# A change to a kernel

A Trainium2 kernel in Tile for eight cores. Each change is traced through the code before it is run; then its result is given, and at the end why.

## The inputs

From the reference program:

~~~python
kernel_name = 'mk_seq_preln_d1_jaxref_r8_f909ba'
_drawn_inputs = setup_float32
def setup_float32(seed: int=0):
    np.random.seed(seed)
    _w = jnp.asarray
    def _L0_attn_setup():
        import jax, jax.numpy as jnp
        import numpy as np
        D_MODEL = 128
        N_HEADS = 16
        D_K = D_MODEL // N_HEADS
        B, S = (4, 256)
        key = jax.random.key(0)
        ks = jax.random.split(key, 9)
        sc = 1.0 / np.sqrt(D_MODEL)
        return {'x': jax.random.normal(ks[0], (B, S, D_MODEL), dtype=jnp.float32), 'Wq': jax.random.normal(ks[1], (D_MODEL, D_MODEL), dtype=jnp.float32) * sc, 'bq': jax.random.normal(ks[2], (D_MODEL,), dtype=jnp.float32) * 0.02, 'Wk': jax.random.normal(ks[3], (D_MODEL, D_MODEL), dtype=jnp.float32) * sc, 'bk': jax.random.normal(ks[4], (D_MODEL,), dtype=jnp.float32) * 0.02, 'Wv': jax.random.normal(ks[5], (D_MODEL, D_MODEL), dtype=jnp.float32) * sc, 'bv': jax.random.normal(ks[6], (D_MODEL,), dtype=jnp.float32) * 0.02, 'Wo': jax.random.normal(ks[7], (D_MODEL, D_MODEL), dtype=jnp.float32) * sc, 'bo': jax.random.normal(ks[8], (D_MODEL,), dtype=jnp.float32) * 0.02}
    _L0_attn_in = _L0_attn_setup()
    def _L0_ffn_setup():
        import jax, jax.numpy as jnp
        import numpy as np
        B, S, D, F, E = (8, 128, 128, 512, 8)
        EPS = 1e-05
        key = jax.random.key(0)
        ks = jax.random.split(key, 4)
        s = 0.02
        return {'input_features': jax.random.normal(ks[0], (B, S, D), jnp.float32), 'centroids': jax.random.normal(ks[1], (E, D), jnp.float32) * 0.1, 'ln_g': jnp.ones((E, D), jnp.float32), 'ln_b': jnp.zeros((E, D), jnp.float32), 'w1': jax.random.normal(ks[2], (E, D, F), jnp.float32) * s, 'b1': jnp.zeros((E, F), jnp.float32), 'w2': jax.random.normal(ks[3], (E, F, D), jnp.float32) * s, 'b2': jnp.zeros((E, D), jnp.float32)}
    _L0_ffn_in = _L0_ffn_setup()
    _d = {'L0_attn_x': _L0_attn_in['x'], 'L0_attn_Wq': _L0_attn_in['Wq'], 'L0_attn_bq': _L0_attn_in['bq'], 'L0_attn_Wk': _L0_attn_in['Wk'], 'L0_attn_bk': _L0_attn_in['bk'], 'L0_attn_Wv': _L0_attn_in['Wv'], 'L0_attn_bv': _L0_attn_in['bv'], 'L0_attn_Wo': _L0_attn_in['Wo'], 'L0_attn_bo': _L0_attn_in['bo'], 'L0_ffn_centroids': _L0_ffn_in['centroids'], 'L0_ffn_ln_g': _L0_ffn_in['ln_g'], 'L0_ffn_ln_b': _L0_ffn_in['ln_b'], 'L0_ffn_w1': _L0_ffn_in['w1'], 'L0_ffn_b1': _L0_ffn_in['b1'], 'L0_ffn_w2': _L0_ffn_in['w2'], 'L0_ffn_b2': _L0_ffn_in['b2']}
    _x0 = _d['L0_attn_x']
    _d['L0_attn_x'] = jax.random.normal(jax.random.fold_in(jax.random.key(0), 1), (4, 1024, 128), dtype=_x0.dtype)
    del _x0
    return _d
def setup_float32(seed=0):
    import zlib
    import numpy as np
    out = dict(_drawn_inputs(seed))
    spreads = {'L0_ffn_ln_g': (1.0, 0.6),
     'L0_ffn_ln_b': (0.0, 2.0),
     'L0_ffn_b1': (0.0, 0.638),
     'L0_ffn_b2': (0.0, 0.1)}
    factors = {'L0_attn_bq': 21.886, 'L0_attn_bk': 64.0}
    for name, (base, spread) in spreads.items():
        noise = np.random.default_rng([zlib.crc32(name.encode()), seed]).standard_normal(out[name].shape)
        drawn = base * np.exp(spread * noise) if base else spread * noise
        out[name] = jnp.asarray(drawn.astype(out[name].dtype))
    for name, factor in factors.items():
        out[name] = (out[name] * factor).astype(out[name].dtype)
    return out
def setup_inputs():
    return {k: jnp.asarray(v).astype(jnp.bfloat16) for k, v in setup_float32(0).items()}
~~~

## The kernel

This version passes the check below.

~~~python
import math
from concourse import mybir
import concourse.bass as bass
from concourse.masks import make_identity
F32 = mybir.dt.float32
BF = mybir.dt.bfloat16
AF = mybir.ActivationFunctionType
OP = mybir.AluOpType
ET = mybir.EngineType
AX = mybir.AxisListType
EPS = 1e-5
NE = 8
BOUND = 64.0
AVG2 = 0.007826805114746094
ONES2 = 1.0019378662109375
def input_shard_spec():
    return {"L0_attn_x": (("core_a", "core_b"), None, None)}
def kernel(tc, ins, outs):
    nc = tc.nc
    out = outs[0]
    x_in = ins["L0_attn_x"]
    with (
        tc.sbuf_pool(name="cst", bufs=1) as cst,
        tc.sbuf_pool(name="pp", bufs=14) as pp,
        tc.sbuf_pool(name="wk", bufs=2) as wk,
        tc.psum_pool(name="ms", bufs=2) as msp,
    ):
        scm = tc.psum_pool(name="sc", bufs=3)
        scp = scm.__enter__()
        C = lambda shape, dt, name: cst.tile(shape, dt, name=name)
        xt = C([128, 2, 2, 2, 128], BF, "xt")
        xtf = xt[:].rearrange("p a h i d -> p (a h i) d")
        xq = C([128, 2, 2, 128], BF, "xq")
        wraw = {n: C([128, 128], BF, "raw" + n) for n in ("Wq", "Wk", "Wv")}
        brow = C([1, 2, 16, 32], BF, "brow")
        bvb = C([128, 16, 8], BF, "bvb")
        wqp = C([128, 16, 32], BF, "wqp")
        wkp = C([128, 16, 32], BF, "wkp")
        zz = C([128, 512], BF, "zz")
        epst = C([128, 1], F32, "epst")
        eps2 = C([128, 1], F32, "eps2")
        mhalf = C([128, 4], F32, "mhalf")
        inve = C([128, 1], F32, "inve")
        one1 = C([1, 128], BF, "one1")
        ident = C([128, 128], BF, "ident")
        vaug = C([128, 8, 16, 32], BF, "vaug")
        wop = C([128, 4, 128], BF, "wop")
        gbc = C([128, 128], BF, "gbc")
        b1r = C([128, 512], BF, "b1r")
        avg = C([128, 128], BF, "avg")
        w1 = C([128, NE, 512], BF, "w1")
        w2 = C([128, 4, NE, 128], BF, "w2")
        b2bc = C([128, NE, 128], BF, "b2bc")
        iota8 = C([128, 8], F32, "iota8")
        identf = C([128, 128], F32, "identf")
        ident3 = C([128, 128], BF, "ident3")
        lastr = C([128, 1], F32, "lastr")
        selc = C([128, 8, 128], BF, "selc")
        mln = C([128, NE, 128], BF, "mln")
        w1p = C([128, NE, 512], BF, "w1p")
        gT = C([128, 72], F32, "gT")
        gTb = C([128, 8], BF, "gTb")
        xT = C([128, 1024], BF, "xT")
        QT = C([128, 4, 512], BF, "QT")
        KT = C([128, 4, 1024], BF, "KT")
        KTi = KT[:].rearrange("p g (a n) -> p (g a) n", a=2)
        QTi = QT[:].rearrange("p g (t n) -> p (g t) n", t=4)
        Pd = C([128, 4, 4, 512], BF, "Pd")
        bcol = C([128, 8], F32, "bcol")
        xnb = [C([128, 128], BF, f"xnb{i}") for i in range(2)]
        xbt = C([128, 128], BF, "xbt")
        sq = C([128, 4, 1536], BF, "sq")
        blk = C([128, 4], BF, "blk")
        nm2 = C([128, 2], BF, "nm2")
        flag = C([1, 1], mybir.dt.int32, "flag")
        st = C([128, 8, 6], F32, "st")
        mv = C([128, 8, 2], F32, "mv")
        rstd = C([128, 8], F32, "rstd")
        nmr = C([128, 8], F32, "nmr")
        xh = C([128, 8, 128], BF, "xh")
        with tc.manual_schedule():
            half_pe = nc.tensor.partition_id() % 2
            xv = x_in[0].rearrange("(h p a i) d -> a p h (i d)", h=2, a=2, i=2)
            for a in range(2):
                nc.sync.dma_start(out=xt[:, a].rearrange("p h i d -> p h (i d)"), in_=xv[a])
            for n in ("Wk", "Wq"):
                nc.scalar.dma_start(out=wraw[n][:], in_=ins["L0_attn_" + n][:, :])
            nc.scalar.preload_act_table_set("natural_log_exp_and_others")
            nc.vector.memset(zz[:].bitcast(F32), 0.0)
            nc.vector.memset(brow[:].bitcast(F32), 0.0)
            nc.vector.memset(brow[:, 1, :, 8:9], 1.0)
            nc.sync.dma_start(out=brow[:, 1, :, 0:8], in_=ins["L0_attn_bk"][:].rearrange("(o h d) -> o h d", o=1, d=8))
            nc.sync.dma_start(out=brow[:, 0, :, 0:8], in_=ins["L0_attn_bq"][:].rearrange("(o h d) -> o h d", o=1, d=8))
            nc.sync.dma_start(out=wraw["Wv"][:], in_=ins["L0_attn_Wv"][:, :])
            nc.sync.dma_start(out=bvb[:].rearrange("p h d -> p (h d)"), in_=ins["L0_attn_bv"][:].partition_broadcast(128))
            make_identity(nc, ident[:])
            nc.gpsimd.memset(one1[:], 1.0)
            nc.gpsimd.memset(gbc[:], 0.0)
            nc.gpsimd.memset(b1r[:].bitcast(F32), 0.0)
            nc.gpsimd.memset(avg[:].bitcast(F32), AVG2)
            nc.sync.dma_start(out=gbc[0:8, :], in_=ins["L0_ffn_ln_g"][:, :])
            nc.sync.dma_start(out=gbc[32:40, :], in_=ins["L0_ffn_ln_b"][:, :])
            nc.sync.dma_start(out=gbc[64:72, :], in_=ins["L0_ffn_centroids"][:, :])
            nc.sync.dma_start(out=b1r[0:8, :], in_=ins["L0_ffn_b1"][:, :])
            for e in range(0, NE, 2):
                nc.sync.dma_start(out=w1[:, e:e + 2, :], in_=ins["L0_ffn_w1"][e:e + 2, :, :].rearrange("e d f -> d e f"))
            nc.gpsimd.memset(wop[:], 0.0)
            for j in range(4):
                nc.sync.dma_start(
                    out=wop[32 * j:32 * j + 8, :, :],
                    in_=ins["L0_attn_Wo"][:, :].rearrange("(g j d) m -> j d g m", g=4, j=4)[j],
                )
            nc.sync.dma_start(out=wop[8:9, 0, :], in_=ins["L0_attn_bo"][:].rearrange("(o m) -> o m", o=1))
            nc.sync.dma_start(out=b2bc[:].rearrange("p e m -> p (e m)"), in_=ins["L0_ffn_b2"][:, :].rearrange("e m -> (e m)").partition_broadcast(128))
            for f in range(4):
                nc.sync.dma_start(out=w2[:, f], in_=ins["L0_ffn_w2"][:, f * 128:(f + 1) * 128, :].rearrange("e f m -> f e m"))
            nc.gpsimd.memset(vaug[:].bitcast(F32), ONES2)
            nc.gpsimd.memset(mhalf[:], -0.5)
            nc.gpsimd.memset(inve[:], math.exp(-1.0))
            nc.gpsimd.tensor_copy(lastr[:], ident[:, 127:128])
            nc.gpsimd.tensor_scalar(ident3[:], ident[:], lastr[:], None, op0=OP.subtract)
            nc.gpsimd.memset(ident3[:, 127:128], 0.0)
            nc.gpsimd.memset(selc[:].bitcast(F32), 0.0)
            nc.gpsimd.tensor_copy(selc[:, :, 127:128].rearrange("k e o -> k (e o)"), ident[:, 0:8])
            nc.gpsimd.tensor_copy(identf[:], ident[:])
            nc.gpsimd.iota(iota8[:], pattern=[[1, 8]], base=0, channel_multiplier=0, allow_small_or_imprecise_dtypes=True)
            for i in range(2):
                nc.gpsimd.memset(xnb[i][:, 127:128], 1.0)
            nc.gpsimd.memset(blk[:], 0.0)
            for j in range(4):
                nc.gpsimd.memset(blk[32 * j:32 * j + 32, j:j + 1], 1.0)
            half_pool = nc.gpsimd.partition_id() % 2
            nc.gpsimd.tensor_copy(xq[:], xt[:, :, bass.ds(half_pool, 1), :, :].rearrange("p a h i d -> p a (h i) d"))
            nc.vector.memset(epst[:], EPS)
            nc.vector.memset(eps2[:], EPS * EPS)
            nc.vector.memset(wkp[:].bitcast(F32), 0.0)
            nc.vector.memset(wqp[:].bitcast(F32), 0.0)
            nc.vector.memset(xbt[:], 1.0)
            def prep_w(dst, n):
                nc.vector.tensor_copy(dst[:, :, 0:8], wraw[n][:].rearrange("p (h d) -> p h d", d=8))
            def stats(i):
                nc.vector.bn_stats(st[:, i, :], xtf[:, i, :])
            def aggr(i):
                nc.vector.bn_aggr(mv[:, i, :], st[:, i, :])
            def norm(i):
                nc.vector.tensor_scalar(xh[:, i, :], xtf[:, i, :], mv[:, i, 0:1], rstd[:, i:i + 1], op0=OP.subtract, op1=OP.mult)
            warm = msp.tile([128, 512], F32, tag="m", name="warm")
            def spin(n, w=512, warm=warm):
                for _ in range(n):
                    nc.tensor.matmul(warm[:, 0:w], zz[:, 0:128], zz[:, 0:w], start=True, stop=True, skip_group_check=True)
            bp = msp.tile([128, 8], F32, tag="m", name="bp")
            spin(10)
            prep_w(wkp, "Wk")
            stats(0)
            stats(1)
            aggr(0)
            stats(2)
            aggr(1)
            stats(3)
            aggr(2)
            aggr(3)
            nc.scalar.activation(rstd[:, 0:4], mv[:, 0:4, 1], AF.Ln, bias=epst[:])
            nc.scalar.activation(rstd[:, 0:4], rstd[:, 0:4], AF.Exp, scale=-0.5)
            prep_w(wqp, "Wq")
            stats(4)
            stats(5)
            nc.vector.scalar_tensor_tensor(nmr[:, 3:4], mv[:, 3:4, 0], -1.0, rstd[:, 3:4], op0=OP.mult, op1=OP.mult)
            for i in range(3):
                norm(i)
            nc.scalar.activation(xh[:, 3, :], xtf[:, 3, :], AF.Identity, scale=rstd[:, 3:4], bias=nmr[:, 3:4])
            tps = [scp.tile([128, 256], BF, tag="s", name="tp") for _ in range(2)]
            for i in range(4):
                nc.tensor.transpose(tps[i // 2][:, (i % 2) * 128:(i % 2 + 1) * 128], xh[:, i, :], ident[:])
            for i in range(8):
                nc.tensor.matmul(bp[:, i:i + 1], brow[:].rearrange("o a h d -> o (a h d)")[:, i * 128:(i + 1) * 128], one1[:, 0:1], start=(i == 0), stop=True, skip_group_check=True)
            spin(2)
            stats(6)
            nc.vector.tensor_copy(xT[:, 0:256], tps[0][:])
            nc.scalar.copy(xT[:, 256:512], tps[1][:])
            nc.vector.tensor_copy(bcol[:], bp[:])
            stats(7)
            for i in range(4, 8):
                aggr(i)
            nc.scalar.activation(rstd[:, 4:8], mv[:, 4:8, 1], AF.Ln, bias=epst[:])
            nc.scalar.activation(rstd[:, 4:8], rstd[:, 4:8], AF.Exp, scale=-0.5)
            wqf = wqp[:].rearrange("p h d -> p (h d)")
            wkf = wkp[:].rearrange("p h d -> p (h d)")
            xTv = xT[:].rearrange("p (a h n) -> p a h n", a=2, h=2)
            def bias_add(dst, src, b):
                nc.vector.tensor_scalar(dst, src, b, None, op0=OP.add)
            def mm_q(t):
                ps = msp.tile([128, 4, 128], F32, tag="m", name="qps")
                for g in range(4):
                    nc.tensor.matmul(ps[:, g, :], wqf[:, g * 128:(g + 1) * 128], xTv[:, t // 2, bass.ds(half_pe, 1), (t % 2) * 128:(t % 2 + 1) * 128], start=True, stop=True)
                return ps
            def add_q(ps, t, g0):
                nc.vector.tensor_tensor(QT[:, g0:4, t * 128:(t + 1) * 128], ps[:, g0:4, :], bcol[:, g0:4].unsqueeze(2).to_broadcast([128, 4 - g0, 128]), op=OP.add)
            qps = mm_q(0)
            kpp = []
            for i in range(2):
                kps = scp.tile([128, 256], F32, tag="s", name="kps")
                nc.tensor.matmul(kps[:], wkf[:, 0:128], xT[:, i * 256:(i + 1) * 256], start=True, stop=True)
                kpp.append(kps)
            bias_add(QT[:, 0, 0:128], qps[:, 0], bcol[:, 0:1])
            bias_add(KT[:, 0, 0:256], kpp[0][:], bcol[:, 4:5])
            nc.scalar.activation(KT[:, 0, 256:512], kpp[1][:], AF.Identity, bias=bcol[:, 4:5])
            kps1 = msp.tile([128, 512], F32, tag="m", name="kps1")
            nc.tensor.matmul(kps1[:], wkf[:, 128:256], xT[:, 0:512], start=True, stop=True)
            add_q(qps, 0, 1)
            bias_add(KT[:, 1, 0:512], kps1[:], bcol[:, 5:6])
        def proj_q(t):
            add_q(mm_q(t), t, 0)
        def proj_k(g, a):
            ps = msp.tile([128, 512], F32, tag="m", name="kps")
            nc.tensor.matmul(ps[:], wkf[:, g * 128:(g + 1) * 128], xT[:, a * 512:(a + 1) * 512], start=True, stop=True)
            bias_add(KT[:, g, a * 512:(a + 1) * 512], ps[:], bcol[:, 4 + g:5 + g])
        def ln_c():
            for i in range(4, 8):
                norm(i)
            tp = msp.tile([128, 512], BF, tag="m", name="tp")
            for i in range(4):
                nc.tensor.transpose(tp[:, i * 128:(i + 1) * 128], xh[:, 4 + i, :], ident[:])
            nc.vector.tensor_copy(xT[:, 512:1024], tp[:])
        def proj_v(a):
            ps = msp.tile([128, 4, 16, 8], F32, tag="m", name="vps")
            for i in range(4):
                nc.tensor.matmul(ps[:, i].rearrange("p h d -> p (h d)"), xT[:, (a * 4 + i) * 128:(a * 4 + i + 1) * 128], wraw["Wv"][:], start=True, stop=True)
            nc.vector.tensor_tensor(
                vaug[:, a * 4:a * 4 + 4, :, 0:8], ps[:],
                bvb[:].unsqueeze(1).to_broadcast([128, 4, 16, 8]), op=OP.add)
        sc_scale = 1.0 / math.sqrt(8.0)
        order = [(0, g, a) for a in range(2) for g in range(4)]
        order += [(t, g, a) for t in range(1, 4) for g in range(4) for a in range(2)]
        P = {}
        def at_g(ap, g):
            if isinstance(g, int):
                return ap[:, g]
            return ap[:, bass.ds(g, 1)].rearrange("p o n -> p (o n)")
        def score_mm(t, g, a, ss=None):
            if ss is None:
                ss = [scp.tile([128, 2, 512], F32, tag="s", name="s") for _ in range(2)]
            for u in range(4):
                for j in range(4):
                    kt = a * 4 + u
                    nc.tensor.matmul(
                        ss[j // 2][:, j % 2, u * 128:(u + 1) * 128],
                        KT[32 * j:32 * j + 32, g, kt * 128:(kt + 1) * 128],
                        QT[32 * j:32 * j + 32, g, t * 128:(t + 1) * 128],
                        start=True, stop=True,
                    )
            return ss
        def score_exp(ss, dst=None):
            if dst is None:
                dst = [pp.tile([128, 2, 512], BF, tag="p", name="p") for _ in range(2)]
            for s, p in zip(ss, dst):
                nc.scalar.activation(p[:], s[:], AF.Exp, scale=sc_scale)
            return dst
        obs = {}
        cur = {}
        def pv_half(t, g, a, ps=None, v=None):
            if a == 0:
                cur["o"] = msp.tile([128, 128], F32, tag="m", name="o")
            o = cur["o"]
            if ps is None:
                ps = P[(t, g, a)]
            for u in range(4):
                for j in range(4):
                    nc.tensor.matmul(
                        o[32 * j:32 * j + 32, :], vaug[:, a * 4 + u, 4 * g + j, :] if v is None else v[:, a * 4 + u, j, :],
                        ps[j // 2][:, j % 2, u * 128:(u + 1) * 128],
                        start=(a == 0 and u == 0), stop=(a == 1 and u == 3),
                    )
            if a == 1:
                attn_norm(t, g, o[:])
        def pv(t, g):
            pv_half(t, g, 0)
            pv_half(t, g, 1)
        def attn_norm(t, g, o):
            if t not in obs:
                obs[t] = wk.tile([128, 4, 128], BF, tag="ob", name="ob")
            ot = wk.tile([128, 4, 32], F32, tag="ot", name="ot")
            nc.vector.transpose(ot[:].rearrange("p a d -> p (a d)"), o)
            rc = wk.tile([128, 4], F32, tag="rc", name="rc")
            nc.vector.reciprocal(rc[:], ot[:, :, 8])
            on = wk.tile([128, 4, 32], BF, tag="on", name="on")
            nc.vector.tensor_tensor(on[:], ot[:], rc[:].unsqueeze(2).to_broadcast([128, 4, 32]), op=OP.mult)
            nc.vector.transpose(at_g(obs[t][:], g), on[:].rearrange("p a d -> p (a d)"))
        def sq_k(g, a):
            nc.gpsimd.tensor_tensor(sq[:, g, 512 + a * 512:1024 + a * 512], KT[:, g, a * 512:(a + 1) * 512], KT[:, g, a * 512:(a + 1) * 512], op=OP.mult)
        def sq_q(g):
            (nc.gpsimd if g < 2 else nc.vector).tensor_tensor(sq[:, g, 0:512], QT[:, g, :], QT[:, g, :], op=OP.mult)
        def norms_mm():
            ps = msp.tile([128, 48, 4], F32, tag="m", name="nps")
            for i in range(12):
                for g in range(4):
                    nc.tensor.matmul(ps[:, 4 * i + g, :], sq[:, g, i * 128:(i + 1) * 128], blk[:], start=True, stop=True)
            nc.vector.reduce_max(nm2[:, 0:1], ps[:, 0:16, :], axis=AX.XY)
            nc.vector.reduce_max(nm2[:, 1:2], ps[:, 16:48, :], axis=AX.XY)
        def flag_mm():
            ps = msp.tile([1, 2, 128], F32, tag="m", name="fps")
            for i in range(2):
                nc.tensor.matmul(ps[:, i, :], nm2[:, i:i + 1], ident[:], start=True, stop=True)
            fm = wk.tile([1, 2], F32, tag="fm", name="fm")
            nc.vector.reduce_max(fm[:], ps[:], axis=AX.X)
            nc.vector.tensor_scalar(fm[:, 0:1], fm[:, 0:1], fm[:, 1:2], None, op0=OP.mult)
            nc.vector.tensor_scalar(flag[:], fm[:, 0:1], 8.0 * BOUND * BOUND, None, op0=OP.is_gt)
        def vaugi(i):
            return vaug[:, bass.ds((i % 2) * 4, 4), bass.ds((i // 2) * 4, 4), :]
        def stage(i, t, ng):
            q = wk.tile([128, 128], BF, tag="fq", name="fq")
            k = wk.tile([128, 512], BF, tag="fk", name="fk")
            nc.vector.tensor_copy(q[:], QT[:, bass.ds(i // 2, 1), t * 128:(t + 1) * 128].rearrange("p o n -> p (o n)"))
            nc.vector.tensor_copy(k[:], KTi[:, bass.ds(i, 1), :].rearrange("p o n -> p (o n)"))
            return q, k
        def redo(q, k, dst):
            for j in range(4):
                ps = msp.tile([128, 512], F32, tag="m", name="rs")
                for u in range(4):
                    nc.tensor.matmul(ps[:, u * 128:(u + 1) * 128], k[32 * j:32 * j + 32, u * 128:(u + 1) * 128], q[32 * j:32 * j + 32, :], start=True, stop=True)
                nc.scalar.activation(dst(j), ps[:], AF.Exp, scale=sc_scale)
        def guard(n, ahead):
            rv = nc.values_load(flag[0:1, 0:1], min_val=0, max_val=1)
            with tc.If(rv != 0, preferred_fallthrough_block=True):
                mx = wk.tile([128, 16, 4, 2], F32, tag="mx", name="mx")
                with tc.For_i(0, 16) as i:
                    q = wk.tile([128, 128], BF, tag="fq", name="fq")
                    k = wk.tile([128, 1024], BF, tag="fk2", name="fk2")
                    nc.vector.tensor_copy(q[:], QTi[:, bass.ds(i, 1), :].rearrange("p o n -> p (o n)"))
                    nc.vector.tensor_copy(k[:], KT[:, bass.ds(i // 4, 1), :].rearrange("p o n -> p (o n)"))
                    mi = wk.tile([128, 4, 2], F32, tag="mi", name="mi")
                    for j in range(4):
                        for a in range(2):
                            ps = msp.tile([128, 512], F32, tag="m", name="ms")
                            nc.tensor.matmul(ps[:], q[32 * j:32 * j + 32, :], k[32 * j:32 * j + 32, a * 512:(a + 1) * 512], start=True, stop=True)
                            nc.vector.reduce_max(mi[:, j, a:a + 1], ps[:], axis=AX.X)
                    nc.vector.tensor_copy(mx[:, bass.ds(i, 1), :, :].rearrange("p o j a -> p (o j) a"), mi[:])
                mxb = wk.tile([128, 4, 16], F32, tag="mxb", name="mxb")
                nc.vector.reduce_max(mxb[:], mx[:].rearrange("p i j a -> p j i a"), axis=AX.X)
                mxn = wk.tile([128, 64], BF, tag="mxn", name="mxn")
                nc.vector.tensor_scalar(mxn[:], mxb[:].rearrange("p j i -> p (j i)"), -1.0, None, op0=OP.mult)
                tps = msp.tile([64, 128], BF, tag="m", name="mtp")
                nc.tensor.transpose(tps[:], mxn[:], ident[:])
                mT = wk.tile([64, 128], BF, tag="mT", name="mT")
                nc.vector.tensor_copy(mT[:], tps[:])
                for j in range(4):
                    nc.sync.dma_start(out=QT[32 * j + 8:32 * j + 9, :, :].rearrange("o g (t n) -> o (g t) n", t=4), in_=mT[16 * j:16 * j + 16, :])
                osb = wk.tile([128, 4, 2, 128], F32, tag="osb", name="osb")
                osi = osb[:].rearrange("p g a n -> p (g a) n")
                with tc.For_i(0, 8) as i:
                    q, k = stage(i, 0, 8)
                    v = wk.tile([128, 4, 4, 32], BF, tag="fv", name="fv")
                    nc.vector.tensor_copy(v[:], vaugi(i))
                    fp = wk.tile([128, 4, 512], BF, tag="fp", name="fp")
                    redo(q, k, lambda j: fp[:, j, :])
                    o = msp.tile([128, 128], F32, tag="m", name="o")
                    for u in range(4):
                        for j in range(4):
                            nc.tensor.matmul(o[32 * j:32 * j + 32, :], v[:, u, j, :], fp[:, j, u * 128:(u + 1) * 128], start=(u == 0), stop=(u == 3))
                    nc.vector.tensor_copy(osi[:, bass.ds(i, 1), :].rearrange("p o n -> p (o n)"), o[:])
                for g in range(4):
                    nc.vector.tensor_tensor(osb[:, g, 0, :], osb[:, g, 0, :], osb[:, g, 1, :], op=OP.add)
                    attn_norm(0, g, osb[:, g, 0, :])
                with tc.For_i(0, n) as i:
                    q, k = stage(i, 1, n)
                    fp = wk.tile([128, 4, 512], BF, tag="fp", name="fp")
                    redo(q, k, lambda j: fp[:, j, :])
                    nc.vector.tensor_copy(Pd[:, bass.ds(i, 1), :, :].rearrange("p o j n -> p (o j) n"), fp[:])
                score_mm(*ahead[0], ahead[1])
        def setup_slices():
            def s_gbc():
                ps = msp.tile([128, 128], BF, tag="m", name="gps")
                nc.tensor.transpose(ps[:], gbc[:], ident[:])
                nc.vector.tensor_copy(gT[:], ps[:, 0:72])
                nc.vector.tensor_copy(gTb[:], ps[:, 0:8])
                nc.gpsimd.tensor_tensor(mln[:], ident3[:].unsqueeze(1).to_broadcast([128, NE, 128]), gTb[:].unsqueeze(2).to_broadcast([128, NE, 128]), op=OP.mult)
                nc.gpsimd.tensor_copy(mln[:, :, 127:128].rearrange("p e o -> p (e o)"), gT[:, 32:40])
            yield s_gbc
            for e in range(NE):
                def s_w(e=e):
                    ps = msp.tile([128, 512], F32, tag="m", name="w1ps")
                    nc.tensor.matmul(ps[:], mln[:, e, :], w1[:, e, :], start=True, stop=False)
                    nc.tensor.matmul(ps[:], selc[:, e, :], b1r[:], start=False, stop=True)
                    nc.vector.tensor_copy(w1p[:, e, :], ps[:])
                yield s_w
        evp = [cst.tile([128, 8, 2, 128], BF, name=f"every{a}") for a in range(2)]
        mine = [cst.tile([128, 128], BF, name=f"mine{t}") for t in range(4)]
        tlp = []
        class Post:
            def __init__(self, t, cc, tail=False):
                self.t, self.cc, self.tail = t, cc, tail
            def ps(self, shape, dt, name):
                if self.tail:
                    return tlp[0].tile(shape, dt, tag="t", name=name)
                return msp.tile(shape, dt, tag="m", name=name)
            def outp(self):
                t = self.t
                ps = self.ps([128, 128], F32, "ops")
                for g in range(4):
                    nc.tensor.matmul(ps[:], obs[t][:, g, :], wop[:, g, :], start=(g == 0), stop=(g == 3))
                x1 = wk.tile([128, 128], F32, tag="x1", name="x1")
                nc.vector.tensor_tensor(x1[:], ps[:], xq[:, t // 2, t % 2, :], op=OP.add)
                s6 = wk.tile([128, 6], F32, tag="s6", name="s6")
                nc.vector.bn_stats(s6[:], x1[:])
                m2 = wk.tile([128, 2], F32, tag="m2", name="m2")
                nc.vector.bn_aggr(m2[:], s6[:])
                ve = wk.tile([128, 2], F32, tag="ve", name="ve")
                if self.tail:
                    lv = wk.tile([128, 2], F32, tag="lv", name="lv")
                    r2 = wk.tile([128, 2], F32, tag="r2", name="r2")
                    nc.scalar.activation(lv[:, 1:2], m2[:, 1:2], AF.Ln, scale=1.0 + EPS, bias=eps2[:])
                    nc.scalar.activation(r2[:, 1:2], lv[:, 1:2], AF.Exp, scale=-0.5)
                    nc.scalar.activation(lv[:, 0:1], m2[:, 1:2], AF.Ln, bias=epst[:])
                    nc.scalar.activation(r2[:, 0:1], lv[:, 0:1], AF.Exp, scale=-0.5)
                    xn = wk.tile([128, 128], F32, tag="xn", name="xn")
                    nc.vector.tensor_scalar(xn[:], x1[:], m2[:, 0:1], r2[:, 1:2], op0=OP.subtract, op1=OP.mult)
                nc.vector.tensor_scalar(ve[:, 0:1], m2[:, 1:2], EPS, None, op0=OP.add)
                nc.vector.tensor_scalar(ve[:, 1:2], m2[:, 1:2], 1.0 + EPS, EPS * EPS, op0=OP.mult, op1=OP.add)
                if not self.tail:
                    r2 = wk.tile([128, 2], F32, tag="r2", name="r2")
                    nc.gpsimd.tensor_tensor(r2[:], ve[:], mhalf[:, 0:2], op=OP.pow)
                    xn = wk.tile([128, 128], F32, tag="xn", name="xn")
                    nc.vector.tensor_scalar(xn[:], x1[:], m2[:, 0:1], r2[:, 1:2], op0=OP.subtract, op1=OP.mult)
                xb = xnb[t % 2]
                if not self.tail:
                    nc.gpsimd.tensor_copy(xb[:, 0:127], xn[:, 0:127])
                rho = wk.tile([128, 1], F32, tag="rho", name="rho")
                nc.vector.scalar_tensor_tensor(rho[:], ve[:, 1:2], r2[:, 0:1], r2[:, 1:2], op0=OP.mult, op1=OP.mult)
                xs = wk.tile([128, 128], F32, tag="xs", name="xs")
                ab = wk.tile([128, 2], F32, tag="ab", name="ab")
                nc.vector.tensor_scalar(ab[:, 0:1], r2[:, 0:1], 1.0, None, op0=OP.add)
                nc.vector.scalar_tensor_tensor(ab[:, 1:2], m2[:, 0:1], -1.0, r2[:, 0:1], op0=OP.mult, op1=OP.mult)
                nc.gpsimd.tensor_scalar(xs[:], x1[:], ab[:, 0:1], ab[:, 1:2], op0=OP.mult, op1=OP.add)
                self.xn, self.xs, self.rho, self.xb = xn, xs, rho, xb
            def tr(self):
                if self.tail:
                    ps = self.ps([128, 128], F32, "xbps")
                    nc.tensor.transpose(ps[:], self.xn[:], identf[:])
                    nc.scalar.copy(xbt[0:127, :], ps[0:127, :])
                ps = self.ps([128, 128], F32, "xnps")
                nc.tensor.transpose(ps[:], self.xn[:], identf[:])
                xnf = wk.tile([128, 128], F32, tag="xnf", name="xnf")
                nc.vector.tensor_copy(xnf[:], ps[:])
                self.xnf = xnf
            def route(self):
                t = self.t
                ps = self.ps([128, 8], F32, "afps")
                nc.tensor.matmul(ps[:], self.xnf[:], gT[:, 64:72], start=True, stop=True)
                af = wk.tile([128, 8], F32, tag="af", name="af")
                nc.vector.tensor_copy(af[:], ps[:])
                m8 = wk.tile([128, 8], F32, tag="m8", name="m8")
                i8 = wk.tile([128, 8], mybir.dt.uint32, tag="i8", name="i8")
                nc.vector.max_with_indices(out_max=m8[:], out_indices=i8[:], in_=af[:])
                i0 = wk.tile([128, 1], F32, tag="i0", name="i0")
                nc.vector.tensor_copy(i0[:], i8[:, 0:1])
                oh = wk.tile([128, 8], BF, tag="oh", name="oh")
                nc.vector.tensor_scalar(oh[:], iota8[:], i0[:], None, op0=OP.is_equal)
                if not self.tail:
                    dm = wk.tile([128, NE, 128], BF, tag="dm", name="dm")
                    nc.gpsimd.tensor_tensor(dm[:], ident[:].unsqueeze(1).to_broadcast([128, NE, 128]), oh[:].unsqueeze(2).to_broadcast([128, NE, 128]), op=OP.mult)
                    self.dm = dm
                z = wk.tile([128, 1], F32, tag="z", name="z")
                nc.vector.tensor_scalar(z[:], m8[:, 0:1], self.rho[:], -80.0, op0=OP.mult, op1=OP.max)
                ez = wk.tile([128, 1], F32, tag="ez", name="ez")
                if self.tail:
                    nc.scalar.activation(ez[:], z[:], AF.Exp, scale=-1.0)
                else:
                    nc.gpsimd.tensor_tensor(ez[:], inve[:], z[:], op=OP.pow)
                nc.vector.tensor_scalar(ez[:], ez[:], 1.0, None, op0=OP.add)
                nc.vector.reciprocal(ez[:], ez[:])
                am = wk.tile([128, 8], F32, tag="am", name="am")
                nc.vector.tensor_scalar(am[:], oh[:], ez[:], None, op0=OP.mult)
                self.am = am
                if self.tail:
                    return
                bt = wk.tile([128, NE, 128], F32, tag="bt", name="bt")
                nc.gpsimd.tensor_tensor(bt[:], b2bc[:], am[:].unsqueeze(2).to_broadcast([128, NE, 128]), op=OP.mult)
                nc.gpsimd.tensor_add(bt[:, 0:4, :], bt[:, 0:4, :], bt[:, 4:8, :])
                nc.gpsimd.tensor_add(bt[:, 0:2, :], bt[:, 0:2, :], bt[:, 2:4, :])
                nc.gpsimd.tensor_add(bt[:, 0, :], bt[:, 0, :], bt[:, 1, :])
                nc.gpsimd.tensor_add(self.xs[:], self.xs[:], bt[:, 0, :])
            def xm(self, q):
                if q == 0:
                    self.xmt = wk.tile([128, NE, 128], BF, tag="xm", name="xm")
                    self.ht = wk.tile([128, 4, 128], BF, tag="ht", name="ht")
                ps = self.ps([128, 4, 128], F32, "xmps")
                nc.tensor.matmul(ps[:], self.xb[:], self.dm[:, 4 * q:4 * q + 4, :], start=True, stop=True)
                (nc.scalar.copy if self.tail else nc.vector.tensor_copy)(self.xmt[:, 4 * q:4 * q + 4, :], ps[:])
            def h(self, f, n=1):
                ps = self.ps([128, n, 128], F32, "hps")
                for i in range(n):
                    for e in range(NE):
                        nc.tensor.matmul(ps[:, i, :], w1p[:, e, (f + i) * 128:(f + i + 1) * 128], self.xmt[:, e, :], start=(e == 0), stop=(e == NE - 1))
                if self.tail:
                    nc.scalar.activation(self.ht[:, f:f + n, :], ps[:], AF.Relu)
                else:
                    nc.vector.tensor_scalar(self.ht[:, f:f + n, :], ps[:], 0.0, None, op0=OP.max)
            def hh(self, q):
                self.h(2 * q, 2)
            def y(self, q, n=2):
                ps = self.ps([128, n, 128], F32, "yps")
                for f in range(4):
                    nc.tensor.matmul(ps[:], self.ht[:, f, :], w2[:, f, 2 * q:2 * q + n, :], start=(f == 0), stop=(f == 3))
                if not self.tail:
                    self.comb(ps, 2 * q, n)
                    return
                yt = wk.tile([128, n, 128], F32, tag="yt", name="yt")
                for i in range(n):
                    e = 2 * q + i
                    nc.scalar.activation(yt[:, i, :], ps[:, i, :], AF.Copy, scale=self.am[:, e:e + 1])
                if q == 0:
                    nc.gpsimd.tensor_add(yt[:, 0, :], yt[:, 0, :], self.xs[:])
                    self.yt = yt
                    return
                nc.gpsimd.tensor_add(self.yt[:], self.yt[:], yt[:])
                if q == 3:
                    nc.gpsimd.tensor_add(mine[self.t][:], self.yt[:, 0, :], self.yt[:, 1, :])
                    self.send()
            def yy(self, q):
                self.y(2 * q, 4)
            def comb(self, ps, e0, n):
                for i in range(n):
                    e = e0 + i
                    dst = mine[self.t] if e == NE - 1 else self.xs
                    nc.vector.scalar_tensor_tensor(dst[:], ps[:, i, :], self.am[:, e:e + 1], self.xs[:], op0=OP.mult, op1=OP.add)
                if e0 + n == NE:
                    self.send()
            def send(self):
                cc, t = self.cc, self.t
                ev = evp[t // 2]
                cc.remote_dma_broadcast_einops(ev[:, :, t % 2, :], mine[t][:], remote_sem=cc.sems[t], repeat="R p f -> S p R f")
                if t % 2 == 1:
                    for i in (t - 1, t):
                        cc.wait_inc(cc.sems[i], 16, acquire=[ev[:, :, i % 2, :]])
                    nc.sync.dma_start(out=oview[:, 0:4, t - 1:t + 1, :], in_=ev[:, 0:4])
                    (nc.scalar if t == 3 else nc.sync).dma_start(out=oview[:, 4:8, t - 1:t + 1, :], in_=ev[:, 4:8])
            def dense(self, p2):
                hts = {}
                def hd(e):
                    ps = self.ps([128, 4, 128], F32, "hps")
                    for f in range(4):
                        nc.tensor.matmul(ps[:, f, :], w1p[:, e, f * 128:(f + 1) * 128], xbt[:], start=True, stop=True)
                    ht = wk.tile([128, 4, 128], BF, tag=f"hd{e}", name="hd")
                    if e in (2, 4):
                        nc.vector.tensor_scalar(ht[:], ps[:], 0.0, None, op0=OP.max)
                    else:
                        nc.scalar.activation(ht[:], ps[:], AF.Relu)
                    hts[e] = ht
                def yd(e0, n):
                    ps = self.ps([128, n, 128], F32, "yps")
                    nc.tensor.matmul(ps[:], avg[:], b2bc[:, e0:e0 + n, :], start=True, stop=False, skip_group_check=True)
                    for i in range(n):
                        e = e0 + i
                        for f in range(4):
                            nc.tensor.matmul(ps[:, i, :], hts[e][:, f, :], w2[:, f, e, :], start=False, stop=(f == 3), skip_group_check=True)
                    for i in range(n):
                        e = e0 + i
                        if e == 1:
                            nc.vector.tensor_scalar(acc[1][:], ps[:, i, :], self.am[:, e:e + 1], None, op0=OP.mult)
                        else:
                            nc.vector.scalar_tensor_tensor(acc[e % 2][:], ps[:, i, :], self.am[:, e:e + 1], acc[e % 2][:], op0=OP.mult, op1=OP.add)
                    if e0 + n == NE:
                        nc.vector.tensor_tensor(mine[self.t][:], acc[0][:], acc[1][:], op=OP.add)
                        self.send()
                acc = [self.xs, wk.tile([128, 128], F32, tag="acc1", name="acc1")]
                for e in range(5):
                    hd(e)
                p2.y(2)
                hd(5)
                hd(6)
                p2.y(3)
                hd(7)
                yd(0, 2)
                yd(2, 2)
                yd(4, 2)
                yd(6, 1)
                yd(7, 1)
        oview = out[:, :, :].rearrange("b (h p t) d -> p (b h) t d", h=2, t=4)
        with tc.collective(replica_groups=[list(range(8))], shared_outs=[e[:] for e in evp], sems=4) as cc:
            with tc.manual_schedule(engines={ET.PE, ET.Activation}):
                todo = {k: [] for k in range(0, 40)}
                def at(k, *fns):
                    todo[k].extend(fns)
                L = lambda f, *a: (lambda: f(*a))
                at(0, L(proj_k, 2, 0), L(sq_k, 0, 0), L(sq_k, 1, 0))
                at(1, L(proj_k, 3, 0), L(sq_k, 2, 0))
                at(2, ln_c, L(sq_k, 3, 0))
                at(3, L(proj_k, 0, 1), L(proj_k, 1, 1), L(sq_k, 0, 1), L(sq_k, 1, 1))
                at(4, L(proj_k, 2, 1), L(proj_k, 3, 1), L(sq_k, 2, 1), L(sq_k, 3, 1))
                sl = list(setup_slices())
                at(5, L(proj_v, 0), L(proj_v, 1))
                at(6, L(proj_q, 1), L(proj_q, 2), sl[0])
                at(7, L(proj_q, 3), *[L(sq_q, g) for g in range(4)])
                at(9, norms_mm)
                at(10, flag_mm)
                GUARD = 11
                for g in range(4):
                    todo[6 + g].insert(0, L(pv, 0, g))
                    for t in range(1, 4):
                        todo[8 * t + 2 * g + 3].insert(0, L(pv, t, g))
                posts = [Post(t, cc) for t in range(3)] + [Post(3, cc, True)]
                def place(b, plan):
                    for k, names in plan.items():
                        for nm in names.split():
                            p, nm = posts[int(nm[0])], nm[1:]
                            f = getattr(p, nm.rstrip("0123456789"))
                            at(b + k, L(f, int(nm[-1])) if nm[-1].isdigit() else f)
                for e, k in enumerate([8, 9, 10, 11, 12, 13, 14, 15]):
                    at(k, sl[1 + e])
                place(0, {11: "0outp", 13: "0tr", 14: "0route", 16: "0xm0", 17: "0xm1",
                          18: "0hh0 1outp", 20: "0hh1 1tr", 21: "1route", 22: "0yy0", 23: "1xm0", 24: "0yy1 1xm1",
                          25: "1h0", 26: "2outp 1h1", 27: "1h2", 28: "2tr 1h3 2route", 29: "1y0", 30: "1y1 1y2", 31: "1y3"})
                S = {}
                def tick(k):
                    if k not in S:
                        S[k] = score_mm(*order[k])
                    dst = [Pd[:, k - 8, 2 * i:2 * i + 2, :] for i in range(2)] if 8 <= k <= GUARD else None
                    P[order[k]] = score_exp(S[k], dst)
                    if k == GUARD:
                        S[k + 1] = score_mm(*order[k + 1])
                        spin(3, 512, msp.tile([128, 512], F32, tag="m", name="warm"))
                        guard(k - 7, (order[k + 1], S[k + 1]))
                    for fn in todo[k]:
                        fn()
                with tc.manual_schedule(engines={ET.DVE}):
                    for k in range(0, 6):
                        tick(k)
                for k in range(6, 32):
                    tick(k)
            p2, p3 = posts[2], posts[3]
            scm.__exit__(None, None, None)
            with tc.psum_pool(name="tl", bufs=6) as tl, tc.manual_schedule(engines={ET.PE}):
                tlp.append(tl)
                p2.tail = True
                pv_half(3, 3, 0)
                pv_half(3, 3, 1)
                p2.xm(0)
                p2.xm(1)
                p3.outp()
                for f in range(4):
                    p2.h(f)
                p2.y(0)
                p3.tr()
                p2.y(1)
                p3.route()
                p3.dense(p2)
~~~

## The check

Each version is built for the chip and then run in the instruction-level simulator with its race detector on. The run must end, and the outputs must be finite and agree with the reference within bounds. A version can fail by a data race, a semaphore race, a deadlock, NaN or inf, wrong values, a read of memory that it has not written, or a refusal by the build. The simulator fills memory that was never written with NaN and refuses most reads of bytes that still belong to an earlier tile. Tile gives a tile its slot at its first write; tiles of one tag take their slots in the order in which the code first writes them, while other ready work may be reordered; a deadlock over slots is found when the kernel is built. The race detector takes semaphore waits and drains, with what follows from them, as order. Queue order serves between TensorE's matmuls and transposes, except in the row-tile case below; on another engine it does not order a compute instruction's write after an earlier compute instruction's read, whatever the distance. It also counts as data races, when nothing orders them, two engines on one PSUM bank and 32-partition quadrant, reads included; two matmuls from different row tiles of one tiling mode into one bank and quadrant; and two Pool instructions in which different Q7 cores both read or both write the same 16 partitions, the cores being counted from each operand's start partition. A wait on an engine's compute instruction covers its earlier compute instructions. Most reads of SBUF or PSUM bytes last written under another tensor's name are refused, padding included.

## Change 1, to the kernel above

~~~diff
--- before.py
+++ after.py
@@ -23,6 +23,7 @@
         tc.sbuf_pool(name="cst", bufs=1) as cst,
         tc.sbuf_pool(name="pp", bufs=14) as pp,
         tc.sbuf_pool(name="wk", bufs=2) as wk,
+        tc.sbuf_pool(name="on", bufs=1) as on,
         tc.psum_pool(name="ms", bufs=2) as msp,
     ):
         scm = tc.psum_pool(name="sc", bufs=3)
@@ -65,7 +66,7 @@
         KT = C([128, 4, 1024], BF, "KT")
         KTi = KT[:].rearrange("p g (a n) -> p (g a) n", a=2)
         QTi = QT[:].rearrange("p g (t n) -> p (g t) n", t=4)
-        Pd = C([128, 4, 4, 512], BF, "Pd")
+        Pd = C([128, 5, 4, 512], BF, "Pd")
         bcol = C([128, 8], F32, "bcol")
         xnb = [C([128, 128], BF, f"xnb{i}") for i in range(2)]
         xbt = C([128, 128], BF, "xbt")
@@ -282,9 +283,9 @@
             nc.vector.transpose(ot[:].rearrange("p a d -> p (a d)"), o)
             rc = wk.tile([128, 4], F32, tag="rc", name="rc")
             nc.vector.reciprocal(rc[:], ot[:, :, 8])
-            on = wk.tile([128, 4, 32], BF, tag="on", name="on")
-            nc.vector.tensor_tensor(on[:], ot[:], rc[:].unsqueeze(2).to_broadcast([128, 4, 32]), op=OP.mult)
-            nc.vector.transpose(at_g(obs[t][:], g), on[:].rearrange("p a d -> p (a d)"))
+            onr = wk.tile([128, 4, 32], BF, tag="on", name="on")
+            nc.vector.tensor_tensor(onr[:], ot[:], rc[:].unsqueeze(2).to_broadcast([128, 4, 32]), op=OP.mult)
+            nc.vector.transpose(at_g(obs[t][:], g), onr[:].rearrange("p a d -> p (a d)"))
         def sq_k(g, a):
             nc.gpsimd.tensor_tensor(sq[:, g, 512 + a * 512:1024 + a * 512], KT[:, g, a * 512:(a + 1) * 512], KT[:, g, a * 512:(a + 1) * 512], op=OP.mult)
         def sq_q(g):
@@ -307,8 +308,8 @@
         def vaugi(i):
             return vaug[:, bass.ds((i % 2) * 4, 4), bass.ds((i // 2) * 4, 4), :]
         def stage(i, t, ng):
-            q = wk.tile([128, 128], BF, tag="fq", name="fq")
-            k = wk.tile([128, 512], BF, tag="fk", name="fk")
+            q = on.tile([128, 128], BF, tag="fq", name="fq")
+            k = on.tile([128, 512], BF, tag="fk", name="fk")
             nc.vector.tensor_copy(q[:], QT[:, bass.ds(i // 2, 1), t * 128:(t + 1) * 128].rearrange("p o n -> p (o n)"))
             nc.vector.tensor_copy(k[:], KTi[:, bass.ds(i, 1), :].rearrange("p o n -> p (o n)"))
             return q, k
@@ -321,36 +322,36 @@
         def guard(n, ahead):
             rv = nc.values_load(flag[0:1, 0:1], min_val=0, max_val=1)
             with tc.If(rv != 0, preferred_fallthrough_block=True):
-                mx = wk.tile([128, 16, 4, 2], F32, tag="mx", name="mx")
+                mx = on.tile([128, 16, 4, 2], F32, tag="mx", name="mx")
                 with tc.For_i(0, 16) as i:
-                    q = wk.tile([128, 128], BF, tag="fq", name="fq")
-                    k = wk.tile([128, 1024], BF, tag="fk2", name="fk2")
+                    q = on.tile([128, 128], BF, tag="fq", name="fq")
+                    k = on.tile([128, 1024], BF, tag="fk2", name="fk2")
                     nc.vector.tensor_copy(q[:], QTi[:, bass.ds(i, 1), :].rearrange("p o n -> p (o n)"))
                     nc.vector.tensor_copy(k[:], KT[:, bass.ds(i // 4, 1), :].rearrange("p o n -> p (o n)"))
-                    mi = wk.tile([128, 4, 2], F32, tag="mi", name="mi")
+                    mi = on.tile([128, 4, 2], F32, tag="mi", name="mi")
                     for j in range(4):
                         for a in range(2):
                             ps = msp.tile([128, 512], F32, tag="m", name="ms")
                             nc.tensor.matmul(ps[:], q[32 * j:32 * j + 32, :], k[32 * j:32 * j + 32, a * 512:(a + 1) * 512], start=True, stop=True)
                             nc.vector.reduce_max(mi[:, j, a:a + 1], ps[:], axis=AX.X)
                     nc.vector.tensor_copy(mx[:, bass.ds(i, 1), :, :].rearrange("p o j a -> p (o j) a"), mi[:])
-                mxb = wk.tile([128, 4, 16], F32, tag="mxb", name="mxb")
+                mxb = on.tile([128, 4, 16], F32, tag="mxb", name="mxb")
                 nc.vector.reduce_max(mxb[:], mx[:].rearrange("p i j a -> p j i a"), axis=AX.X)
-                mxn = wk.tile([128, 64], BF, tag="mxn", name="mxn")
+                mxn = on.tile([128, 64], BF, tag="mxn", name="mxn")
                 nc.vector.tensor_scalar(mxn[:], mxb[:].rearrange("p j i -> p (j i)"), -1.0, None, op0=OP.mult)
                 tps = msp.tile([64, 128], BF, tag="m", name="mtp")
                 nc.tensor.transpose(tps[:], mxn[:], ident[:])
-                mT = wk.tile([64, 128], BF, tag="mT", name="mT")
+                mT = on.tile([64, 128], BF, tag="mT", name="mT")
                 nc.vector.tensor_copy(mT[:], tps[:])
                 for j in range(4):
                     nc.sync.dma_start(out=QT[32 * j + 8:32 * j + 9, :, :].rearrange("o g (t n) -> o (g t) n", t=4), in_=mT[16 * j:16 * j + 16, :])
-                osb = wk.tile([128, 4, 2, 128], F32, tag="osb", name="osb")
+                osb = on.tile([128, 4, 2, 128], F32, tag="osb", name="osb")
                 osi = osb[:].rearrange("p g a n -> p (g a) n")
                 with tc.For_i(0, 8) as i:
                     q, k = stage(i, 0, 8)
-                    v = wk.tile([128, 4, 4, 32], BF, tag="fv", name="fv")
+                    v = on.tile([128, 4, 4, 32], BF, tag="fv", name="fv")
                     nc.vector.tensor_copy(v[:], vaugi(i))
-                    fp = wk.tile([128, 4, 512], BF, tag="fp", name="fp")
+                    fp = on.tile([128, 4, 512], BF, tag="fp", name="fp")
                     redo(q, k, lambda j: fp[:, j, :])
                     o = msp.tile([128, 128], F32, tag="m", name="o")
                     for u in range(4):
@@ -362,7 +363,7 @@
                     attn_norm(0, g, osb[:, g, 0, :])
                 with tc.For_i(0, n) as i:
                     q, k = stage(i, 1, n)
-                    fp = wk.tile([128, 4, 512], BF, tag="fp", name="fp")
+                    fp = on.tile([128, 4, 512], BF, tag="fp", name="fp")
                     redo(q, k, lambda j: fp[:, j, :])
                     nc.vector.tensor_copy(Pd[:, bass.ds(i, 1), :, :].rearrange("p o j n -> p (o j) n"), fp[:])
                 score_mm(*ahead[0], ahead[1])
@@ -539,7 +540,7 @@
                     ps = self.ps([128, 4, 128], F32, "hps")
                     for f in range(4):
                         nc.tensor.matmul(ps[:, f, :], w1p[:, e, f * 128:(f + 1) * 128], xbt[:], start=True, stop=True)
-                    ht = wk.tile([128, 4, 128], BF, tag=f"hd{e}", name="hd")
+                    ht = on.tile([128, 4, 128], BF, tag=f"hd{e}", name="hd")
                     if e in (2, 4):
                         nc.vector.tensor_scalar(ht[:], ps[:], 0.0, None, op0=OP.max)
                     else:
@@ -561,7 +562,7 @@
                     if e0 + n == NE:
                         nc.vector.tensor_tensor(mine[self.t][:], acc[0][:], acc[1][:], op=OP.add)
                         self.send()
-                acc = [self.xs, wk.tile([128, 128], F32, tag="acc1", name="acc1")]
+                acc = [self.xs, on.tile([128, 128], F32, tag="acc1", name="acc1")]
                 for e in range(5):
                     hd(e)
                 p2.y(2)
@@ -592,11 +593,11 @@
                 at(7, L(proj_q, 3), *[L(sq_q, g) for g in range(4)])
                 at(9, norms_mm)
                 at(10, flag_mm)
-                GUARD = 11
+                GUARD = 12
                 for g in range(4):
                     todo[6 + g].insert(0, L(pv, 0, g))
                     for t in range(1, 4):
-                        todo[8 * t + 2 * g + 3].insert(0, L(pv, t, g))
+                        todo[8 * t + 2 * g + 3 + (t == 1 and g == 0)].insert(0, L(pv, t, g))
                 posts = [Post(t, cc) for t in range(3)] + [Post(3, cc, True)]
                 def place(b, plan):
                     for k, names in plan.items():
@@ -606,7 +607,7 @@
                             at(b + k, L(f, int(nm[-1])) if nm[-1].isdigit() else f)
                 for e, k in enumerate([8, 9, 10, 11, 12, 13, 14, 15]):
                     at(k, sl[1 + e])
-                place(0, {11: "0outp", 13: "0tr", 14: "0route", 16: "0xm0", 17: "0xm1",
+                place(0, {12: "0outp", 14: "0tr", 15: "0route", 17: "0xm0", 18: "0xm1",
                           18: "0hh0 1outp", 20: "0hh1 1tr", 21: "1route", 22: "0yy0", 23: "1xm0", 24: "0yy1 1xm1",
                           25: "1h0", 26: "2outp 1h1", 27: "1h2", 28: "2tr 1h3 2route", 29: "1y0", 30: "1y1 1y2", 31: "1y3"})
                 S = {}
@@ -617,7 +618,6 @@
                     P[order[k]] = score_exp(S[k], dst)
                     if k == GUARD:
                         S[k + 1] = score_mm(*order[k + 1])
-                        spin(3, 512, msp.tile([128, 512], F32, tag="m", name="warm"))
                         guard(k - 7, (order[k + 1], S[k + 1]))
                     for fn in todo[k]:
                         fn()
~~~

### Trace

**Step 1. The hunks in order.**
- A pool `on`, `bufs=1`, is opened in SBUF beside `wk`.
- `Pd` grows from 4 to 5 entries of `[4, 512]` BF.
- In `attn_norm` the local tile `on` becomes `onr`, with the pool (`wk`) and tag unchanged.
- `stage` and `guard` take `fq`, `fk`, `mx`, `fk2`, `mi`, `mxb`, `mxn`, `mT`, `osb`, `fv` and `fp` from `on`.
- `dense` takes `hd{e}` and `acc1` from `on`.
- `GUARD` goes from 11 to 12. `pv(1, 0)` moves by one tick.
- The plan of `place` has new keys for post 0: 12, 14, 15, 17, 18.
- The `spin(3, ...)` and its `warm` tile before `guard` are removed.

**Step 2. The name `on`.** Does any function still bind `on` locally and so shadow the pool? In `attn_norm` the three uses are `onr = wk.tile(...)`, the multiply into `onr[:]` and the transpose from `onr[:]`. No other assignment to `on` is printed, so `stage`, `guard` and `dense` see the pool as a closure variable.

**Step 3. Space.** `Pd` grows by 4 × 512 × 2 = 4096 bytes per partition. Against that, `hd0`..`hd7` fall from 16 slots of 1024 bytes to 8, which alone gives back 8192 bytes. `fp` and `osb` each give back a further 4096. The total shrinks.

**Step 4. One slot per tag in `on`.** Can a tile wait on itself? In the first loop `q`, `k` and `mi` are written by VectorE, read by the matmuls and by the copy into `mx`, and never used after the trip. In the other loops `fq` and `fk` end with the matmuls in `redo`, and `fp` ends with the copy into `Pd`, or with the `o` matmuls. `mx`, `mxb`, `mxn`, `mT` and `osb` have one tile each. In `dense`, `tag=f"hd{e}"` gives eight separate tags and each is requested once; `acc1` is requested once. No second tile needs a slot whose last reader comes after that tile's own first write. No cycle over slots shows.

**Step 5. `Pd` indices.** `dst` is `Pd[:, k - 8, ...]` for `8 <= k <= GUARD`, so k = 8, 9, 10, 11, 12 use entries 0 to 4, which is the new size. The call is `guard(5, ...)`. `order[8]` to `order[12]` are (1,0,0), (1,0,1), (1,1,0), (1,1,1), (1,2,0). In `stage(i, 1, n)` the query group is `i // 2` = 0, 0, 1, 1, 2 and `KTi[i]` is g·2 + a = 0, 1, 2, 3, 4. Trip 4 rebuilds (1,2,0), which matches.

**Step 6. Readers of `Pd` against the guard.** Does a PV read `Pd` before the guard rewrites it? The tick of `pv(1, 0)` is 8 + 0 + 3 + 1 = 12, and `tick(12)` runs `guard` before `for fn in todo[k]`. `pv(1, 1)` sits at 13 and `pv(1, 2)` at 15. The shift term is what closes this. The PVs for t = 0 end at tick 9, before the guard, and the guard recomputes `obs[0]` through `attn_norm(0, g, ...)`.

**Step 7. The look-ahead scores.** `S[13]` is produced for `order[13]` = (1,2,1) before the guard, and `score_mm(*ahead[0], ahead[1])` repeats it into the same tiles inside the If. `tick(13)` finds 13 in `S` and only runs the exponentials. The `s` tag of pool `sc` has 3 slots. At tick 12 two hold `S[12]`, whose `score_exp` is emitted before `S[13]` is first written, so they come free.

**Step 8. The removed spin.** The `warm` tile was written by matmuls on `zz` and read by nobody. Its removal takes away one `m` slot use and no wait that other code needs.

**Step 9. Post 0 against the guard.** `obs[0]` is read by `0outp`, now at tick 12, in `todo[12]`, after the guard. `0tr` at 14 and `0route` at 15 follow. `dm` is made in `route` and read by `xm`, whose first call is at 17.

**Step 10. The keys of the plan.** The dictionary now reads `{12: "0outp", 14: "0tr", 15: "0route", 17: "0xm0", 18: "0xm1",` and on the next line `18: "0hh0 1outp", 20: "0hh1 1tr", ...`. Before the change the keys were 16 and 17, and 18 occurred once. Do two entries with key 18 merge? In a Python dict literal a repeated key keeps the last value. `plan[18]` is therefore `"0hh0 1outp"`, and the string `"0xm1"` is gone without an error.

**Step 11. What `place` then schedules.** `for k, names in plan.items()` gives tick 17 `posts[0].xm(0)` and tick 18 `posts[0].hh(0)` and `posts[1].outp()`. No other entry holds `0xm1`: the later ones name `1xm0` and `1xm1`, and the tail calls `p2.xm(0)` and `p2.xm(1)`. Nothing calls `posts[0].xm(1)`.

**Step 12. The bytes concerned.** `xm(0)` makes `self.xmt = wk.tile([128, NE, 128], BF, tag="xm")` and writes `self.xmt[:, 0:4, :]`. `xm(1)` was the only writer of `self.xmt[:, 4:8, :]`. At tick 18 `hh(0)` calls `h(0, 2)`, whose loop runs `for e in range(NE)` with `self.xmt[:, e, :]` as moving operand. For e = 0 to 3 the bytes are written; for e = 4 the matmul reads 256 bytes per partition that no instruction has written. The tile is the first of tag `xm`, so its slot holds no earlier tile of the tag either. The read recurs for e = 5, 6, 7 and again in `hh(1)`.

**Step 13. What follows from that read.** The unwritten half is NaN by the simulator's fill, and the sum over e in PSUM would carry it. The first event is the read itself at tick 18. It depends on no schedule, because no writer exists on any schedule.

**Step 14. Remaining places.** Posts 1 and 2 keep both their `xm` calls before their first `h`: `1xm0` at 23, `1xm1` at 24, `1h0` at 25. `ob` has two slots. `obs[0]` is last read by `0outp` at 12, well before `obs[2]` is first written at tick 19.

**Step 15. Weighing.** The pool move, the fifth `Pd` entry and the moved PV all trace through. The one fault found is the duplicated key 18, which drops `0xm1`, so `h` for post 0 reads half of `xmt` that was never written. That is certain. NaN in post 0's values is its consequence, so E is the next most likely name for it. The forecast is a failure by a read of never-written memory.

Verdict before the run: it reads memory that it has not written, or goes out of bounds (chance of passing: 3 in 100).

### Result

The version read memory that it had not written, or went out of bounds.

~~~text
concourse.bass_interp.WorkerFailure: Worker process crashed during simulation: 1 (exit code 1), 2 (exit code 1), 3 (exit code 1), 4 (exit code 1), 5 (exit code 1), 6 (exit code 1), 7 (exit code 1), 8 (exit code 1)
Worker 1 raised RuntimeError: Attempt to read data for sbuf tensor xm_1473 (id: 162) accessed memory that's uninitialized
(The other workers' errors are in this exception's `raised`, and on stderr.)
~~~

## Trying a fix

Step 10 found the repeated key 18 that drops `0xm1`, and step 12 the read. The message's `xm_1473` is a tile named `xm`, likely post 0's; all eight workers crash, and the cut text quotes only worker 1's. The repair joins both entries under one key 18.

~~~diff
--- before.py
+++ after.py
@@ -608,6 +608,6 @@
                 for e, k in enumerate([8, 9, 10, 11, 12, 13, 14, 15]):
                     at(k, sl[1 + e])
-                place(0, {12: "0outp", 14: "0tr", 15: "0route", 17: "0xm0", 18: "0xm1",
-                          18: "0hh0 1outp", 20: "0hh1 1tr", 21: "1route", 22: "0yy0", 23: "1xm0", 24: "0yy1 1xm1",
+                place(0, {12: "0outp", 14: "0tr", 15: "0route", 17: "0xm0",
+                          18: "0xm1 0hh0 1outp", 20: "0hh1 1tr", 21: "1route", 22: "0yy0", 23: "1xm0", 24: "0yy1 1xm1",
                           25: "1h0", 26: "2outp 1h1", 27: "1h2", 28: "2tr 1h3 2route", 29: "1y0", 30: "1y1 1y2", 31: "1y3"})
                 S = {}
~~~

Tick 18 now calls `posts[0].xm(1)` before `hh(0)`, so entries 4 to 7 of `xmt` are written before any matmul reads them. `dm` from tick 15 is still alive, and the extra PSUM tile is copied out before the two `m` slots must turn round again. No space is added. The remaining risk is a second fault in the one-slot pool or the later guard that the crash hid; the trace found none. Chance of passing: 90 in 100.

The patched version passed the check.

The pass confirms that the patch cures the fault: tick 18 now calls `xm(1)` before `hh(0)`. It adds no wait beyond what the data need and gives up no part of the change. `17: "0xm0 0xm1"` would be another place to mend. The run does not prove each hunk of the change alone, and the patched version was not run on a chip.

## Why change 1 failed

The deciding rule is the check's: a matmul's read of memory that was never written fails. Why no write exists comes from Python, where a repeated key in a dict literal keeps its last value. In the passing kernel the keys 16, 17 and 18 were distinct, and that kept both halves of `xmt` written before `hh(0)`.

A chip would be harmed too, by the code: PSUM would sum products of leftover SBUF bytes, and tokens routed to experts 4 to 7 would lose their input (not run).

The trace in hindsight. The forecast before the first run was right. Steps 10, 11 and 12 decided it, and they hold.

Recounted: `Pd` grows by 4096 bytes and the `hd` tags give back 8 × 1024 = 8192; `pv(1, 1)` is at 13, `pv(1, 2)` at 15 and `pv(2, 0)` at 19; `order[12]` is (1,2,0).

Step 13's NaN spread did not come to be seen, because the read itself stopped the run. The patched version passes with the pool move, the fifth `Pd` entry, the moved PV and the removed spin unchanged, so together they do not fail this check; nothing printed shows whether the arm under `rv != 0` ran.

To carry over. When a change renumbers the ticks of a schedule written as a dict literal, check each key for a duplicate further down the literal, and confirm that every producer call such as `0xm1` is still scheduled before its reader.
